# A change to a kernel

A Trainium2 kernel in raw Bass for eight cores. Each change is traced through the code before it is run; then its result is given, and at the end why.

## The inputs

From the reference program:

~~~python
kernel_name = 'mk_seq_postln_d4_jaxref_r8_7d17a3'
~~~

The reference program's inputs, by name, type and shape, before any split over the cores:

~~~text
L0_attn_x: float32 [16, 256, 128]
L0_attn_Wq: float32 [128, 128]
L0_attn_bq: float32 [128]
L0_attn_Wdown: float32 [128, 32]
L0_attn_bdown: float32 [32]
L0_attn_Wup: float32 [32, 256]
L0_attn_bup: float32 [256]
L0_attn_Wout: float32 [128, 128]
L0_attn_bout: float32 [128]
L0_ffn_wg1: float32 [128, 32]
L0_ffn_bg1: float32 [32]
L0_ffn_wg2: float32 [32, 8]
L0_ffn_w_in: float32 [8, 128, 256]
L0_ffn_w_out: float32 [8, 256, 128]
L1_attn_w_down_q: float32 [64, 128]
L1_attn_w_down_kv: float32 [64, 128]
L1_attn_w_up_q: float32 [1024, 64]
L1_attn_w_up_k: float32 [1024, 64]
L1_attn_w_up_v: float32 [1024, 64]
L1_attn_w_out: float32 [128, 1024]
L1_attn_ln_scale: float32 [128]
L1_attn_ln_bias: float32 [128]
L1_ffn_g_shared: float32 [128]
L1_ffn_W1_s: float32 [2, 128, 512]
L1_ffn_b1_s: float32 [2, 512]
L1_ffn_W2_s: float32 [2, 512, 128]
L1_ffn_b2_s: float32 [2, 128]
L1_ffn_g_routed: float32 [128]
L1_ffn_W1_r: float32 [8, 128, 512]
L1_ffn_b1_r: float32 [8, 512]
L1_ffn_W2_r: float32 [8, 512, 128]
L1_ffn_b2_r: float32 [8, 128]
L1_ffn_centroids: float32 [128, 8]
L2_attn_in_proj_w: float32 [512, 128]
L2_attn_conv_w: float32 [256, 4]
L2_attn_conv_b: float32 [256]
L2_attn_x_proj_w: float32 [40, 256]
L2_attn_dt_proj_w: float32 [256, 8]
L2_attn_dt_proj_b: float32 [256]
L2_attn_A_log: float32 [256, 16]
L2_attn_D: float32 [256]
L2_attn_out_proj_w: float32 [128, 256]
L2_ffn_shared_w1: float32 [512, 128]
L2_ffn_shared_w2: float32 [128, 512]
L2_ffn_experts_w1: float32 [8, 512, 128]
L2_ffn_experts_w2: float32 [8, 128, 512]
L2_ffn_gate_w: float32 [8, 128]
L3_attn_Wq: float32 [128, 128]
L3_attn_bq: float32 [128]
L3_attn_Wk: float32 [128, 128]
L3_attn_bk: float32 [128]
L3_attn_Wv: float32 [128, 128]
L3_attn_bv: float32 [128]
L3_attn_Wo: float32 [128, 128]
L3_attn_bo: float32 [128]
L3_ffn_w_gate: float32 [352, 128]
L3_ffn_w_up: float32 [352, 128]
L3_ffn_w_down: float32 [128, 352]
~~~

## The kernel

This version passes the check below. Parts that the changes do not touch are left out, as marked.

~~~python
from collections import namedtuple
from contextlib import ExitStack
import concourse.bass as bass
from concourse import mybir
F32, F32R, BF16 = mybir.dt.float32, mybir.dt.float32r, mybir.dt.bfloat16
ALU = mybir.AluOpType
ACT = mybir.ActivationFunctionType
AX = mybir.AxisListType
P = 128
NCORES = 8
SEQS, T, D = 16, 256, 128
S = SEQS // NCORES
NTOK = S * T
KC = T // P
NTILE = NTOK // P
# ... lines 16 to 19 left out
class Room(ExitStack):
# ... lines 21 to 23 left out
    def __call__(self, name, shape, dt=F32):
        return self.enter_context(self.nc.sbuf_tensor(f"{self.tag}_{name}", shape, dt, side=self.side))
class Chain:
    def __init__(self, eng, sem):
        self.eng, self.sem, self.k = eng, sem, 0
# ... lines 29 to 32 left out
def mm3(nc, out, wh, wl, xh, xl, start=True, stop=True):
    nc.tensor.matmul(out, wh, xh, start=start, stop=False)
    nc.tensor.matmul(out, wl, xh, start=False, stop=False)
    return nc.tensor.matmul(out, wh, xl, start=False, stop=stop)
class Tail:
# ... lines 38 to 41 left out
        def sem(name):
            return prog.semaphore(f"{room.tag}_{name}{s}")
# ... lines 44 to 60 left out
    def dve_low(self, dve):
        dve.wait_ge(self.xh_kept, 1)
        self.nc.vector.tensor_tensor(self.prog.XL[:, self.cols], self.turn_ps, self.prog.XH[:, self.cols].bitcast(F32),
# ... lines 64 to 67 left out
    def act(self, act):
        act.wait_ge(self.xt_ps, 1)
        act.activation(self.prog.XH[:, self.cols], self.turn_ps, ACT.Copy).then_inc(self.xh_kept, 1)
    def pe(self, pe):
        pe.wait_ge(self.x_done, 1)
        for t in range(KC):
            m = self.nc.tensor.transpose(self.turn_ps[:, t * P:(t + 1) * P], self.x[:, t, :], self.prog.idF[:])
        m.then_inc(self.xt_ps, 1)
class Program:
# ... lines 77 to 79 left out
    def build(self):
        nc = self.nc
        with ExitStack() as c:
            self.X = c.enter_context(nc.sbuf_tensor("X", [P, NTILE, D], F32))
            self.XH = c.enter_context(nc.sbuf_tensor("XH", [P, NTOK], F32R))
            self.XL = c.enter_context(nc.sbuf_tensor("XL", [P, NTOK], F32R))
            self.idF = c.enter_context(nc.sbuf_tensor("idF", [P, P], F32))
# ... lines 87 to 96 left out
            f0_setup, f0 = self.mixture(f0_room, "mlp", ACT.Gelu, 0, 2, turned=False)
# ... lines 98 to 102 left out
            f1_setup, f1 = self.mixture(f1_room, "sigmoid", ACT.Gelu, 2, 4, rms=True, biases=True)
# ... lines 104 to 110 left out
            f2_setup, f2 = self.mixture(f2_room, "logits", ACT.Silu, 1, 4, high_by="vector")
# ... lines 112 to 163 left out
    def load_x(self, first):
        nc, I = self.nc, self.ins
# ... lines 166 to 168 left out
        def sync(sp):
            sp.dma_start(xt_in, I["xt"]).then_inc(xt_loaded, 16)
            first.sync(sp)
            sp.dma_start(self.idF[:], I["ident"]).then_inc(self.x_loaded, 16)
# ... lines 173 to 177 left out
        def scalar(act):
            act.wait_ge(xt_loaded, 16)
            act.activation(self.XH[:], xt_in, ACT.Copy).then_inc(x_high, 1)
            first.scalar(act)
        def vector(dve):
            dve.wait_ge(x_high, 1)
            dve.tensor_tensor(self.XL[:], xt_in, self.XH[:].bitcast(F32), ALU.subtract).then_inc(self.x_low, 1)
            first.vector(dve)
        return Engines(sync, gpsimd, scalar, first.tensor, vector)
    def head_attention(self, sb):
        nc, I, ps = self.nc, self.ins, self.ps
        H, DH, DL = 16, 8, 32
        SCALE = 1.0 / float(DH) ** 0.5
        def sem(name):
            return self.semaphore("a0_" + name)
# ... lines 193 to 209 left out
        def setup_scalar(act):
            act.wait_ge(w_loaded, 32)
            act.activation(wh[:], w_in[:], ACT.Copy)
            act.activation(uh[:], up_in[:], ACT.Copy).then_inc(split, 1)
# ... lines 214 to 218 left out
        def main(load):
# ... lines 220 to 268 left out
            def scalar(act, ahead):
                load.scalar(act)
                act.wait_ge(loaded, LOADED)
                for s in range(S):
                    act.wait_ge(lat_ps[s], 1)
                    act.activation(lat_h[s][:], bB[s][0:DL, 0:T], ACT.Identity, bias=vec[0:DL, 2:3]).then_inc(lat_half[s], 1)
                for s in range(S):
                    act.wait_ge(v_ps[s], 1)
                    act.activation(qkv[s][:, 2, :], bB[s][:, T:2 * T], ACT.Identity, bias=vec[:, 5:6]).then_inc(v_done[s], 1)
                for s in range(S):
                    for t in range(KC):
                        act.wait_ge(tok_ps[s], t + 1)
                        act.activation(tok[s][:, t, 0:2, :, :].rearrange("p k h d -> p (k h d)"),
                                       (bA, bC)[t][s][:, 0:2 * D], ACT.Copy).then_inc(tok_kept[s], 1)
                for s in range(S):
                    for t in range(KC):
                        act.wait_ge(vtok_ps[s], t + 1)
                        act.activation(tok[s][:, t, 2, :, :].rearrange("p h d -> p (h d)"),
                                       (bA, bC)[t][s][:, 2 * D:3 * D], ACT.Copy).then_inc(vtok_kept[s], 1)
                ahead(act)
                for s in range(S):
                    for t in range(KC):
                        act.wait_ge(shifted[s], t + 1)
                        act.activation(pe_[s][:, t, :, :], s_[s][:, t, :, :], ACT.Exp, scale=SCALE).then_inc(exp_done[s], 1)
                for s in range(S):
                    act.wait_ge(ont_ps[s], 1)
                    act.activation(ot[s][:], bB[s][:, 0:T], ACT.Copy).then_inc(ont_kept[s], 1)
                for s in range(S):
                    tail[s].act(act)
            def tensor(pe, ahead):
# ... lines 299 to 302 left out
                for s in range(S):
                    xh, xl = self.XH[:, s * T:(s + 1) * T], self.XL[:, s * T:(s + 1) * T]
                    mm3(nc, bB[s][0:DL, 0:T], wh[:, 2 * D:NW], wl[:, 2 * D:NW], xh, xl).then_inc(lat_ps[s], 1)
                for s in range(S):
                    xh, xl = self.XH[:, s * T:(s + 1) * T], self.XL[:, s * T:(s + 1) * T]
                    mm3(nc, bA[s][:, 0:T], wh[:, 0:D], wl[:, 0:D], xh, xl)
                    mm3(nc, bA[s][:, T:2 * T], wh[:, D:2 * D], wl[:, D:2 * D], xh, xl).then_inc(q_ps[s], 1)
                for s in range(S):
                    pe.wait_ge(lat_split[s], 1)
                    for r, o_ in enumerate((bC[s][:, 0:T], bC[s][:, T:2 * T], bB[s][:, T:2 * T])):
                        m = mm3(nc, o_, uh[:, r * D:(r + 1) * D], ul[:, r * D:(r + 1) * D], lat_h[s][:], lat_l[s][:])
# ... lines 314 to 317 left out
                for s in range(S):
                    pe.wait_ge(qk_done[s], 2)
                    for t in range(KC):
                        for k in range(2):
                            m = nc.tensor.transpose((bA, bC)[t][s][:, k * D:(k + 1) * D], qkv[s][:, k, t * P:(t + 1) * P],
                                                    self.idF[:])
                        m.then_inc(tok_ps[s], 1)
                for s in range(S):
                    pe.wait_ge(v_done[s], 1)
                    for t in range(KC):
                        pe.wait_ge(tok_kept[s], t + 1)
                        nc.tensor.transpose((bA, bC)[t][s][:, 2 * D:3 * D], qkv[s][:, 2, t * P:(t + 1) * P],
                                            self.idF[:]).then_inc(vtok_ps[s], 1)
                for s in range(S):
                    pe.wait_ge(on_done[s], KC)
                    for t in range(KC):
                        m = nc.tensor.transpose(bB[s][:, t * P:(t + 1) * P],
                                                on[s][:, t, :, :].rearrange("p h d -> p (h d)"), self.idF[:])
# ... lines 336 to 384 left out
                        link(v.tensor_reduce(o[s][:, t, :, :],
                                             prod[s][:, t, :].rearrange("p (h d g) -> p h d g", h=H, d=DH), AX.X, ALU.add))
                        v.tensor_tensor(on[s][:, t, :, :], o[s][:, t, :, :],
                                        rec[s][:, t, :].unsqueeze(2).broadcast_to([P, H, DH]), ALU.mult).then_inc(on_done[s], 1)
                for s in range(S):
                    tail[s].dve_stats(dve, link)
                for s in range(S):
                    tail[s].dve_norm(dve)
                for s in range(S):
                    tail[s].dve_low(dve)
            return Engines(sync, gpsimd, scalar, tensor, vector)
        return setup, main
    def mixture(self, sb, router, act_fn, n_shared, ht, rms=False, biases=False, turned=True,
                high_by="scalar"):
        nc, I, ps, tag = self.nc, self.ins, self.ps, sb.tag
        NR = 8
        NE = n_shared + NR
# ... lines 402 to 416 stand in the diff
        rank = sb("rank", [P, NR])
        sel = sb("sel", [2 * GK, NR * P], F32R)
        G = sb("G", [P, NTILE, 2, GK])
        w_in = sb("w_in", [P, RAW, 2 * H])
        w_h, w_l = sb("w_h", [P, WR, 2 * H], F32R), sb("w_l", [P, WR, 2 * H], F32R)
        loads = [(wr_in, "wr"), (rank, "rank")]
        if router == "mlp":
            wg2, bg1 = sb("wg2", [32, NR]), sb("bg1", [32, 1])
            loads += [(wg2, "wg2"), (bg1, "bg1")]
        if biases:
            b1, b2 = sb("b1", [P, NE * ht]), sb("b2", [NE, P])
            loads += [(b1, "b1"), (b2, "b2")]
        if rms:
            gains = sb("gains", [P, 2])
            loads += [(gains, "gains")]
        first_loaded = [sem(f"first_expert_loaded{k}") for k in range(RAW)]
        wr_loaded, sel_loaded, wr_high, first_high, g_set = (sem("router_loaded"), sem("selectors_loaded"), sem("router_high"),
# ... lines 434 to 440 left out
        def setup_scalar(act):
            for e in range(EARLY):
                act.wait_ge(first_loaded[e], 16)
                act.activation(w_h[:, e, :], w_in[:, e, :], ACT.Copy).then_inc(first_high, 1)
            act.wait_ge(wr_loaded, 16 * len(loads))
            act.activation(wrh[:], wr_in[:], ACT.Copy).then_inc(wr_high, 1)
        def setup_vector(dve):
# ... lines 448 to 450 left out
            dve.wait_ge(wr_loaded, 16 * len(loads))
            nc.vector.tensor_copy(wrh[:], wr_in[:]).then_inc(wr_high, 1)
        def setup_gpsimd(pool):
            pool.dma_start(sel[:], I[f"{tag}_sel"]).then_inc(sel_loaded, 16)
            for e in range(EARLY):
                pool.wait_ge(first_high, e + 1)
                pool.tensor_tensor(w_l[:, e, :], w_in[:, e, :], w_h[:, e, :].bitcast(F32), ALU.subtract)
            pool.memset(G[:], 0.0).then_inc(g_set, 1)
            if n_shared:
                pool.wait_ge(g_set, 1)
                pool.memset(G[:, :, 0, 0:n_shared], 1.0)
            pool.wait_ge(wr_high, 1)
            pool.tensor_tensor(wrl[:], wr_in[:], wrh[:].bitcast(F32), ALU.subtract)
            pool.wait_ge(sel_loaded, 16)
        setup = Engines(setup_sync, setup_gpsimd, *((idle, idle, setup_vector) if high_by == "vector" else
                                                    (setup_scalar, idle, idle)))
        def main():
# ... lines 468 to 474 stand in the diff
                hid_r = sb("hid_r", [32, NB])
            if biases:
                gt = sb("gt", [NE, NB])
            if rms:
                st, mv, ve, rs, xn = (sb("st", [P, NTILE, 6]), sb("mv", [P, NTILE, 2]), sb("ve", [P, NTILE]),
                                      sb("rs", [P, NTILE]), sb("xn", [P, NTILE, D]))
                RH, RL = sb("RH", [P, 2, NB], F32R), sb("RL", [P, 2, NB], F32R)
            tail = [Tail(self, sb, s, ps[bH[s]][:, 0:T], ps[bH[s]][:, T:2 * T], gain=2.0 if rms else 1.0) for s in range(S)]
            hid_ps, hid_kept, v_ps = sem("router_hidden"), sem("router_hidden_kept"), sem("logits_ready")
            shifted, exp_done, g_done, once = sem("logits_shifted"), sem("scores_ready"), sem("gates_ready"), sem("dve_chain")
            gt_ps, gt_high, gt_low, bias_ps = sem("gatesT_ready"), sem("gates_high"), sem("gates_low"), sem("gated_biases")
            w_loaded = [sem(f"expert_loaded{k}") for k in range(RAW)]
            w_high, w_low = sem("expert_high"), sem("expert_low")
            gbc_ps, gbc_kept = sem("gate_broadcast"), sem("gate_kept")
            h_ps, h_act, h_high, h_split, o_ps, o_read = (sem("hidden_ready"), sem("hidden_activated"), sem("hidden_high"),
                                                          sem("hidden_split"), sem("out_step"), sem("out_gated"))
            acc_done, last_gated = sem("acc_done"), sem("last_expert_gated")
            if rms:
                sse, rrs, rn_done, rnt_ps, rh_done, rl_done = (sem("mean_squares"), sem("rms_rstd"), sem("rms_ready"),
                                                               sem("rmsT_ready"), sem("rms_high"), sem("rms_low"))
            def acc_count(r):
                return r + 1 if n_shared == 0 else r + 2
            def gate_at(r):
# ... lines 498 to 503 stand in the diff
                if rms:
                    g = 0 if e < n_shared else 1
                    return RH[:, g, :], RL[:, g, :]
                return self.XH[:], self.XL[:]
            def sync(sp, ahead):
                ahead(sp, slice(1, None))
                for e in range(RAW, NE):
                    if e - RAW >= EARLY:
                        sp.wait_ge(w_low, e - RAW - EARLY + 1)
                    sp.dma_start(w_in[:, e % RAW, :], I[f"{tag}_w"][e * P:(e + 1) * P, :]).then_inc(w_loaded[e % RAW], 16)
                ahead(sp, slice(1))
            def gpsimd(pool, ahead):
                def low(e):
                    pool.wait_ge(w_high, e - EARLY + 1)
                    pool.tensor_tensor(w_l[:, e % WR, :], w_in[:, e % RAW, :], w_h[:, e % WR, :].bitcast(F32),
                                       ALU.subtract).then_inc(w_low, 1)
                if rms:
                    pool.wait_ge(sse, 1)
                    pool.tensor_tensor(rs[:], ve[:], self.mhalf[:, 0:NTILE], ALU.pow).then_inc(rrs, 1)
                for e in range(NE):
# ... lines 524 to 526 left out
                    if acc_count(r) > 1 and 0 <= r < NR - 1:
                        pool.wait_ge(o_read, r + 1)
                        pool.wait_ge(acc_done, acc_count(r) - 1)
                        pool.tensor_tensor(acc[:], acc[:], tmp[:, r % 2, :], ALU.add).then_inc(acc_done, 1)
                    for k in range(e * ht, (e + 1) * ht):
                        ahead(pool, pieces(k))
                    if e == NE - EARLY - 1:
                        ahead(pool, slice(1))
                for s in range(S):
                    tail[s].pool(pool)
            def scalar(act, ahead):
                def split(e):
                    if e >= RAW:
                        act.wait_ge(w_loaded[e % RAW], 16 * (e // RAW))
                    if e >= WR:
                        act.wait_ge(o_ps, (e - WR + 1) * ht)
                    act.activation(w_h[:, e % WR, :], w_in[:, e % RAW, :], ACT.Copy).then_inc(w_high, 1)
                if router == "mlp":
                    act.wait_ge(hid_ps, 1)
                    act.activation(hid_r[:], ps[bR][0:32, :], ACT.Gelu, bias=bg1[:, 0:1]).then_inc(hid_kept, 1)
                act.wait_ge(shifted, 1)
                act.activation(te[:], ta[:], ACT.Sigmoid if router == "sigmoid" else ACT.Exp).then_inc(exp_done, 1)
# ... lines 549 to 562 stand in the diff
                        m = act.activation(gst_hi[GK:2 * GK, :], ps[bR][GK:2 * GK, :], ACT.Copy)
                        if biases:
                            m = act.activation(gt[:], ps[bR][0:NE, :], ACT.Copy)
                        m.then_inc(gt_high, 1)
                    for r in range(NR):
                        if gate_at(r) == k:
# ... lines 569 to 575 stand in the diff
                    if n_shared and k == n_shared * ht + LAG - 1:
                        if biases:
                            act.wait_ge(bias_ps, 1)
                        else:
                            act.wait_ge(o_ps, n_shared * ht)
                        act.activation(acc[:], ps[bO[0]][:], ACT.Copy).then_inc(acc_done, 1)
                ahead(act, slice(1))
                for s in range(S if turned else 0):
                    tail[s].act(act)
            def tensor(pe, ahead):
                if router == "mlp":
# ... lines 587 to 603 stand in the diff
                    if j == 0:
                        if e >= EARLY:
                            pe.wait_ge(w_low, e - EARLY + 1)
# ... lines 607 to 613 stand in the diff
                def gates_turned():
                    pe.wait_ge(g_done, 1)
                    for t in range(NTILE):
                        m = nc.tensor.transpose(ps[bR][0:2 * GK, t * P:(t + 1) * P], G[:, t, :, :].rearrange("p u k -> p (u k)"),
                                                self.idF[:])
                    m.then_inc(gt_ps, 1)
# ... lines 620 to 630 stand in the diff
                    pe.wait_ge(h_split, k + 1)
                    first, final = j == 0, j == ht - 1
                    if r < 0:
                        bank, first = bO[0], k == 0
                        final = k == n_shared * ht - 1 and not biases
                    else:
                        bank = bO[(r + (n_shared > 0)) % 2]
                        if first and r == 1 and n_shared:
                            pe.wait_ge(acc_done, 1)
                        elif first and r >= 2:
                            pe.wait_ge(o_read, r - 1)
                    s = slice(H + j * P, H + (j + 1) * P)
                    mm3(nc, ps[bank][:], w_h[:, e % WR, s], w_l[:, e % WR, s], hh[:, k % HR, :], hl[:, k % HR, :],
                        start=first, stop=final).then_inc(o_ps, 1)
                    if biases and k == n_shared * ht - 1:
                        pe.wait_ge(gt_high, 1)
                        nc.tensor.matmul(ps[bank][:], b2[:], gt[:], start=False, stop=True).then_inc(bias_ps, 1)
                for k in range(NU + LAG):
                    if k < NU:
                        hidden(k)
                    if k == GT:
                        gates_turned()
                    for r in range(NR):
                        if gate_at(r) == k:
                            gate(r)
                    if k >= LAG:
                        outward(k - LAG)
                    if k == NU - 1:
                        ahead(pe, slice(1))
                pe.wait_ge(acc_done, acc_count(NR - 2))
                for s in range(S):
                    pe.wait_ge(last_gated, s + 1)
                    for t in range(KC):
                        cols = slice(s * T + t * P, s * T + (t + 1) * P)
                        out = tail[s].out_ps[:, t * P:(t + 1) * P]
                        nc.tensor.matmul(out, acc[:, cols], self.idF[:], start=True, stop=False)
                        m = nc.tensor.matmul(out, tmp[:, (NR - 1) % 2, cols], self.idF[:], start=False, stop=True)
                    m.then_inc(tail[s].y_ps, 1)
                for s in range(S if turned else 0):
                    tail[s].pe(pe)
            def vector(dve, ahead):
                v = nc.vector
                link = Chain(dve, once)
                def wide(m):
                    return m[:].unsqueeze(2).broadcast_to([P, NTILE, NR])
                def choose(vals, out):
                    link(v.tensor_reduce(m1[:], vals[:], AX.X, ALU.max))
                    link(v.tensor_tensor(tb_[:], vals[:], wide(m1), ALU.is_equal))
                    link(v.tensor_tensor(tb_[:], tb_[:], rank[:].unsqueeze(1).broadcast_to([P, NTILE, NR]), ALU.mult))
                    link(v.tensor_reduce(m2[:], tb_[:], AX.X, ALU.max))
# ... lines 681 to 687 stand in the diff
                        link(v.tensor_copy(V[:], logits))
                        link(v.tensor_reduce(m1[:], V[:], AX.X, ALU.max))
                        m = v.tensor_tensor(ta[:], V[:], wide(m1), ALU.subtract)
                    m.then_inc(shifted, 1)
                def choose_first():
                    dve.wait_ge(exp_done, 1)
                    if router == "mlp":
                        link(v.tensor_reduce(m1[:], te[:], AX.X, ALU.add))
                        link(v.reciprocal(m2[:], m1[:]))
                        link(v.tensor_tensor(te[:], te[:], wide(m2), ALU.mult))
                    choose(V if router == "logits" else te, s1)
                def choose_second():
                    vals = V if router == "logits" else te
                    link(v.scalar_tensor_tensor(ta[:].rearrange("p t r -> p (t r)"), s1[:].rearrange("p t r -> p (t r)"), -3e38,
                                                vals[:].rearrange("p t r -> p (t r)"), ALU.mult, ALU.add))
                    choose(ta, s2)
                    link(v.tensor_tensor(s1[:], s1[:], s2[:], ALU.add))
                def set_gates():
                    link(v.tensor_tensor(ta[:], te[:], s1[:], ALU.mult))
                    if router != "mlp":
                        link(v.tensor_reduce(m1[:], (te if router == "sigmoid" else ta)[:], AX.X, ALU.add))
# ... lines 709 to 713 left out
                def low_gates():
                    dve.wait_ge(gt_high, 1)
                    v.tensor_tensor(gst[GK:2 * GK, :], ps[bR][GK:2 * GK, :], gst_hi[GK:2 * GK, :].bitcast(F32),
                                    ALU.subtract).then_inc(gt_low, 1)
                def gated(r):
                    dve.wait_ge(gbc_kept, r + 1)
                    dve.wait_ge(o_ps, (n_shared + r + 1) * ht)
                    out = acc[:] if acc_count(r) == 1 else tmp[:, r % 2, :]
                    if r >= 2 and acc_count(r - 2) > 1:
                        dve.wait_ge(acc_done, acc_count(r - 2))
                    src = ps[bO[(r + (n_shared > 0)) % 2]]
                    if r == NR - 1:
                        for s in range(S):
                            cols = slice(s * T, (s + 1) * T)
                            v.tensor_tensor(out[:, cols], src[:, cols], gsb[:, r % 2, cols], ALU.mult).then_inc(last_gated, 1)
                        return
                    v.tensor_tensor(out, src[:], gsb[:, r % 2, :], ALU.mult).then_inc(o_read, 1)
                    if acc_count(r) == 1:
                        dve.wait_ge(o_read, r + 1)
                        dve.sem_inc(acc_done, 1)
                def gate_experts(k):
                    for r in range(NR):
                        if gated_at(r) == k:
# ... lines 737 to 743 stand in the diff
                    link(v.tensor_tensor(st[:, :, 0], mv[:, :, 0], mv[:, :, 0], ALU.mult))
                    v.tensor_tensor(ve[:], ve[:], st[:, :, 0], ALU.add).then_inc(sse, 1)
                keep_logits()
                if rms:
                    dve.wait_ge(rrs, 1)
                    for t in range(NTILE):
                        m = v.tensor_scalar(xn[:, t, :], self.X[:, t, :], rs[:, t:t + 1], None, ALU.mult)
                    m.then_inc(rn_done, 1)
                choose_first()
# ... lines 753 to 766 stand in the diff
                    if k == n_shared:
                        choose_second()
                    if k == n_shared + 1:
                        set_gates()
                    if k == GT:
                        low_gates()
                    ahead(dve, pieces(k))
                    if k == NU - 1:
                        gate_experts(k)
                ahead(dve, slice(1))
                for s in range(S):
                    tail[s].dve_stats(dve, link)
                for s in range(S):
                    tail[s].dve_norm(dve)
                for s in range(S if turned else 0):
                    tail[s].dve_low(dve)
            return Engines(sync, gpsimd, scalar, tensor, vector)
        return setup, main
    def latent_attention(self, sb):
        nc, I, ps = self.nc, self.ins, self.ps
# ... lines 787 to 790 left out
        HPB = 4
# ... lines 792 to 802 left out
        def sem(name):
            return self.semaphore("a1_" + name)
# ... lines 805 to 808 left out
        sel = sb("sel", [P, HPB, T])
# ... lines 810 to 813 left out
        def setup_sync(sp):
            for n in range(NUP):
                sp.dma_start(up_in[:, n, :], I["a1_up"][:, n * WU:(n + 1) * WU]).then_inc(up_loaded[n], 16)
            for dst, src in ((wd_in, "a1_wd"), (wout, "a1_wout"), (ln, "a1_ln"), (cs, "a1_cs"), (sel, "a1_sel")):
                sp.dma_start(dst[:], I[src]).then_inc(loaded, 16)
        def setup_scalar(act):
            for n in range(NUP):
                act.wait_ge(up_loaded[n], 16)
                act.activation(UH[:, n, :], up_in[:, n, :], ACT.Copy).then_inc(up_high, 1)
            act.wait_ge(loaded, 80)
            act.activation(wdh[:], wd_in[:], ACT.Copy).then_inc(wd_high, 1)
# ... lines 825 to 837 left out
        def main():
            st, mv, ve, rs = sb("st", [P, NTILE, 6]), sb("mv", [P, NTILE, 2]), sb("ve", [P, NTILE]), sb("rs", [P, NTILE])
            hh, hl = sb("hh", [P, NTOK], F32R), sb("hl", [P, NTOK], F32R)
# ... lines 841 to 852 left out
            xn, hf = pt[:, 0, :], pt[:, 1, :]
# ... lines 854 to 891 left out
            def gpsimd(pool, ahead):
                pool.wait_ge(ve_done, 1)
                pool.tensor_tensor(rs[:], ve[:], self.mhalf[:, 0:NTILE], ALU.pow).then_inc(rs_done, 1)
# ... lines 895 to 915 left out
            def scalar(act, ahead):
                for j in range(0, RQK, HPB // HPC):
                    act.activation(KH[:, j:j + HPB // HPC, :, :].rearrange("p j u t -> p (j u) t"), sel[:], ACT.Copy)
                for i in range(S):
                    act.wait_ge(hf_done, i + 1)
                    act.activation(hh[:, i * T:(i + 1) * T], hf[:, i * T:(i + 1) * T], ACT.Copy).then_inc(hh_done, 1)
                for i in range(S):
                    act.wait_ge(c_ps, i + 1)
                    act.activation(C[:, :, i * T:(i + 1) * T], ps[bLAT[i]][:].rearrange("p (r t) -> p r t", r=2),
                                   ACT.Copy).then_inc(ch_done, 1)
                def exp(n):
# ... lines 927 to 929 left out
                    act.activation(pt[:, n % NP, :], ps[bST[n % 2]][:], ACT.Exp, scale=SCALE).then_inc(exp_done, 1)
                def high(g, r):
# ... lines 932 to 935 left out
                    for u, rows in enumerate(HEAD_ROWS):
                        h = act.activation((QH, KH)[r][rows, g % RQK, u, :], qk[rows, m % RT, :], ACT.Copy)
                    h.then_inc(hi_done, 1)
                    if r:
                        if g >= RKC:
                            act.wait_ge(klow_done, g - RKC + 1)
                        act.activation(kc[:, g % RKC, :], qk[:, m % RT, :], ACT.Copy).then_inc(kc_done, 1)
                def turned(w):
# ... lines 944 to 948 left out
                    act.activation(ot[:, j:j + 2, :], ps[bOT[i]][:].rearrange("p (j t) -> p j t", j=2),
                                   ACT.Copy).then_inc(ot_kept, 1)
                act.wait_ge(zeroed, 2)
                for c in range(STEPS):
# ... lines 953 to 961 left out
                    if batch_at(c) is not None:
# ... lines 963 to 967 left out
                        for u, rows in enumerate(MAX_ROWS):
                            m = act.activation(QL[rows, j:j + 2, u, :], ps[bM][0:MR, 0:T].unsqueeze(1).broadcast_to([MR, 2, T]),
                                               ACT.Copy)
                        m.then_inc(nm_kept, 1)
                    for i, k, half in values_at(c):
# ... lines 973 to 976 left out
                        act.activation(va[:, k, half * 8:(half + 1) * 8, 0:DH], ps[bank][:].rearrange("p (h d) -> p h d", d=DH),
                                       ACT.Copy).then_inc(v_kept, 1)
# ... lines 979 to 987 left out
            def tensor(pe, ahead):
                issued = {"values": 0, "turns": 0}
                pe.wait_ge(xn_done, 1)
                for t in range(NTILE):
                    m = nc.tensor.transpose(ps[bPRE][:, t * P:(t + 1) * P], xn[:, t * P:(t + 1) * P], self.idF[:])
                m.then_inc(xnt_ps, 1)
                for i in range(S):
                    pe.wait_ge(hl_done, i + 1)
                    cols = slice(i * T, (i + 1) * T)
                    for r in range(2):
                        w = slice(r * P, (r + 1) * P)
                        m = mm3(nc, ps[bLAT[i]][:, r * T:(r + 1) * T], wdh[:, w], wdl[:, w], hh[:, cols], hl[:, cols])
# ... lines 1000 to 1012 left out
                def values(i, k, half):
# ... lines 1014 to 1016 left out
                    elif half:
# ... lines 1018 to 1039 left out
                def turn_maxima(b):
                    pe.wait_ge(max_done, HPB * (b + 1))
                    for t in range(KC):
                        m = nc.tensor.transpose(ps[bM][0:MR, t * P:(t + 1) * P], negm[:, b, t, :], self.idF[:])
                    m.then_inc(nm_ps, 1)
                def scores(g, u):
# ... lines 1046 to 1052 left out
                    for k in range(KC):
                        out, kt = ps[bST[n % 2]][:, k * T:(k + 1) * T], slice(k * P, (k + 1) * P)
                        m = mm3(nc, out, KH[:, j, u, kt], KL[:, j, kt], QH[:, j, u, :], QL[:, j, u, :])
# ... lines 1056 to 1069 left out
                def turn_heads(w):
# ... lines 1071 to 1079 left out
                    for e in range(2):
                        j = 2 * w % NJ + e
                        for t in range(KC):
                            m = nc.tensor.transpose(ps[bOT[i]][:, e * T + t * P:e * T + (t + 1) * P],
                                                    o[:, t, 2 * j:2 * j + 2, :].rearrange("p h d -> p (h d)"), self.idF[:])
# ... lines 1085 to 1134 left out
            def vector(dve, ahead):
                v = nc.vector
                link = Chain(dve, chain)
                self.norm_stats(link, self.X, st, mv, ve[:], NTILE, LN_EPS).then_inc(ve_done, 1)
                dve.wait_ge(rs_done, 1)
                for t in range(NTILE):
                    m = v.tensor_scalar(xn[:, t * P:(t + 1) * P], self.X[:, t, :], mv[:, t, 0:1], rs[:, t:t + 1], ALU.subtract, ALU.mult)
                m.then_inc(xn_done, 1)
                dve.wait_ge(xnt_ps, 1)
                for i in range(S):
                    cols = slice(i * T, (i + 1) * T)
                    v.tensor_scalar(hf[:, cols], ps[bPRE][:, cols], ln[:, 0:1], ln[:, 1:2], ALU.mult, ALU.add).then_inc(hf_done, 1)
                for i in range(S):
                    cols = slice(i * T, (i + 1) * T)
                    dve.wait_ge(hh_done, i + 1)
                    v.tensor_tensor(hl[:, cols], hf[:, cols], hh[:, cols].bitcast(F32), ALU.subtract).then_inc(hl_done, 1)
# ... lines 1151 to 1216 left out
    def selective_scan(self, sb):
        nc, I, ps = self.nc, self.ins, self.ps
        NST, KCONV, NCH = 16, 4, 2
        NB = NTOK
        NQ = NST * NCH
        RA, RD, RH, RC = 6, 3, 4, 3
        DT = slice(64, 96)
        def sem(name):
            return self.semaphore("m2_" + name)
        w_in, wh, wl = sb("w_in", [P, 4 * P]), sb("wh", [P, 4 * P], F32R), sb("wl", [P, 4 * P], F32R)
        xp_w, dt_w, out_w = sb("xp_w", [P, NCH, P]), sb("dt_w", [P, NCH * P]), sb("out_w", [P, NCH, D])
        sel = sb("sel", [64, 2 * NST * P], F32R)
# ... lines 1229 to 1236 left out
        def setup_scalar(act):
            act.wait_ge(w_loaded, 16)
            act.activation(wh[:], w_in[:], ACT.Copy).then_inc(w_high, 1)
        def setup_gpsimd(pool):
            pool.dma_start(sel[:], I["m2_sel"]).then_inc(sel_loaded, 16)
# ... lines 1242 to 1246 left out
        def main():
            sz, xt, delta, dx, cv = (sb(n, [P, NCH, NB]) for n in ("sz", "xt", "delta", "dx", "cv"))
            bc, bc_hi, dbl = sb("bc", [64, NB], F32R), sb("bc_hi", [64, NB], F32R), sb("dbl", [P, NB])
            ab, en, rl, one, lw = (sb(n, [P, NCH, NB]) for n in ("abs", "en", "relu", "one", "log"))
            dA, dbu, h, hc, cs = (sb(n, [P, k, NB]) for n, k in (("dA", RA), ("dbu", RD), ("h", RH), ("hc", RC), ("cs", 2)))
            y = sb("gated", [P, NCH, NB])
# ... lines 1253 to 1266 left out
            def gpsimd(pool, ahead):
                ahead(pool)
                for q in range(NQ):
# ... lines 1270 to 1274 left out
                    pool.tensor_tensor(hc[:, q % RC, :], h[:, q % RH, :], cs[:, n % 2, :], ALU.mult).then_inc(hc_done, 1)
                for s in range(S):
                    tail[s].pool(pool)
            def scalar(act, ahead):
# ... lines 1279 to 1281 left out
                for k in range(NCH):
                    act.wait_ge(conv_done, k + 1)
                    act.activation(xt[:, k, :], cv[:, k, :], ACT.Silu, bias=cvec[:, k, 0:1]).then_inc(xt_done, 1)
                act.wait_ge(dbl_ps, 1)
                act.activation(dbl[DT, :], ps[bDBL][DT, :], ACT.Copy).then_inc(dt_kept, 1)
                act.activation(bc[0:32, :], ps[bDBL][0:32, :], ACT.Copy)
                act.activation(bc_hi[32:64, :], ps[bDBL][32:64, :], ACT.Copy).then_inc(bc_kept, 1)
                act.activation(am[:, 0, :], a_log[:, 0, :], ACT.Exp)
                ahead(act)
                for k in range(NCH):
                    act.wait_ge(dp_ps, k + 1)
                    act.activation(ab[:, k, :], ps[bDP[k]][:], ACT.Abs, bias=cvec[:, k, 1:2]).then_inc(ab_done, 1)
                for k in range(NCH):
                    act.wait_ge(ab_done, k + 1)
                    act.activation(en[:, k, :], ab[:, k, :], ACT.Exp, scale=-1.0).then_inc(en_done, 1)
                for k in range(NCH):
                    act.activation(rl[:, k, :], ps[bDP[k]][:], ACT.Relu, bias=cvec[:, k, 1:2]).then_inc(rl_done, 1)
                for k in range(NCH):
                    act.wait_ge(en_done, k + 1)
                    act.activation(lw[:, k, :], en[:, k, :], ACT.Ln, bias=1.0).then_inc(lw_done, 1)
                act.activation(am[:, 1, :], a_log[:, 1, :], ACT.Exp).then_inc(a_exp, 1)
                act.wait_ge(a_neg, 1)
                for q in range(NQ):
# ... lines 1305 to 1309 left out
                    act.activation(dA[:, q % RA, :], delta[:, k, :], ACT.Exp, scale=am[:, k, n:n + 1]).then_inc(dA_done, 1)
                    if k == 0:
# ... lines 1312 to 1314 left out
                        act.activation(cs[:, n % 2, :], ps[bC[n % 2]][:], ACT.Copy).then_inc(c_kept, 1)
                for s in range(S):
                    tail[s].act(act)
            def tensor(pe, ahead):
                for bank, k in ((bX[0], 0), (bX[1], 1), (bZ[0], 2), (bZ[1], 3)):
                    s = slice(k * P, (k + 1) * P)
                    mm3(nc, ps[bank][:], wh[:, s], wl[:, s], self.XH[:], self.XL[:]).then_inc(xz_ps, 1)
# ... lines 1322 to 1331 left out
                def broadcast(n):
                    if n >= 2:
                        pe.wait_ge(dbu_done, 2 * n - 2)
                    elif n == 1:
                        pe.wait_ge(bc_kept, 1)
                    nc.tensor.matmul(ps[bB[n % 2]][:], sel[:, n * P:(n + 1) * P], bc[:], start=True, stop=True).then_inc(b_ps, 1)
                    if n >= 2:
                        pe.wait_ge(c_kept, n - 1)
                    nc.tensor.matmul(ps[bC[n % 2]][:], sel[:, (NST + n) * P:(NST + n + 1) * P], bc[:], start=True,
# ... lines 1341 to 1344 left out
                for q in range(NQ):
# ... lines 1346 to 1349 left out
                    nc.tensor.matmul(ps[bY[k]][:], self.idF[:], hc[:, q % RC, :], start=(n == 0),
# ... lines 1351 to 1361 left out
            def vector(dve, ahead):
# ... lines 1363 to 1406 left out
                for q in range(NQ):
# ... lines 1408 to 1411 left out
                    if q >= RH:
                        dve.wait_ge(hc_done, q - RH + 1)
                    for s in range(S):
                        r = slice(s * T, (s + 1) * T)
                        m = v.tensor_tensor_scan(h[:, q % RH, r], dA[:, q % RA, r], dbu[:, q % RD, r], 0.0, ALU.mult, ALU.add)
# ... lines 1417 to 1433 left out
    def window_attention(self, sb):
        nc, I, ps = self.nc, self.ins, self.ps
# ... lines 1436 to 1439 left out
        def sem(name):
            return self.semaphore("a3_" + name)
# ... lines 1442 to 1455 left out
        def setup_scalar(act):
            act.wait_ge(w_loaded, 16)
            act.activation(wh[:], w_in[:], ACT.Copy).then_inc(w_high, 1)
# ... lines 1459 to 1465 left out
        def main():
# ... lines 1467 to 1495 left out
            def scalar(act, ahead):
                for s in range(S):
                    act.wait_ge(qk_ps[s], 1)
                    act.activation(q[s][:], bA[s][:, 0:T], ACT.Identity, bias=vec[:, 0:1])
                    act.activation(kp[s][:, W - 1:], bA[s][:, T:2 * T], ACT.Identity, bias=vec[:, 1:2]).then_inc(qk_kept[s], 1)
                for s in range(S):
                    act.wait_ge(v_ps[s], 1)
                    act.activation(vp[s][:, W - 1:], bB[s][:, 0:T], ACT.Identity, bias=vec[:, 2:3]).then_inc(v_kept[s], 1)
                for s in range(S):
                    act.wait_ge(shifted[s], 1)
                    act.activation(e[s][:], e[s][:], ACT.Exp, scale=SCALE).then_inc(exp_done[s], 1)
                ahead(act)
            def tensor(pe, ahead):
                ahead(pe)
                for s in range(S):
                    xh, xl = self.XH[:, s * T:(s + 1) * T], self.XL[:, s * T:(s + 1) * T]
                    mm3(nc, bA[s][:, 0:T], wh[:, 0:D], wl[:, 0:D], xh, xl)
                    mm3(nc, bA[s][:, T:2 * T], wh[:, D:2 * D], wl[:, D:2 * D], xh, xl).then_inc(qk_ps[s], 1)
                for s in range(S):
                    xh, xl = self.XH[:, s * T:(s + 1) * T], self.XL[:, s * T:(s + 1) * T]
                    mm3(nc, bB[s][:, 0:T], wh[:, 2 * D:], wl[:, 2 * D:], xh, xl).then_inc(v_ps[s], 1)
# ... lines 1517 to 1521 left out
                for s in range(S):
                    pe.wait_ge(den_done[s], 1)
                    for t in range(KC):
                        mm = nc.tensor.matmul(bD[s][:, t * H:(t + 1) * H], den[s][:, t * P:(t + 1) * P], self.idF[:, 0:P:DH],
                                              start=True, stop=True)
                    mm.then_inc(dent_ps[s], 1)
                for s in range(S):
                    pe.wait_ge(rec_done[s], 1)
                    for t in range(KC):
                        mm = nc.tensor.matmul(bD[s][:, T + t * P:T + (t + 1) * P],
                                              recw[s][:, t, :, :].rearrange("p h d -> p (h d)"), self.idF[:],
# ... lines 1533 to 1583 left out
    def fp4_mlp(self, sb):
        nc, I, ps = self.nc, self.ins, self.ps
# ... lines 1586 to 1596 left out
        def sem(name):
            return self.semaphore("f3_" + name)
# ... lines 1599 to 1606 left out
        am, sc, rsc = (both(sb, n, [P, NH // BL]) for n in ("absmax", "scale", "rscale"))
# ... lines 1608 to 1684 left out
        def main():
# ... lines 1686 to 1713 left out
            def scalar(act, ahead):
# ... lines 1715 to 1717 left out
                act.activation(wg[:], ps[1][:, 0:NIP], ACT.Copy)
                act.activation(wu[:], ps[2][:, 0:NIP], ACT.Copy)
                act.activation(wd[:], ps[3][:, 0:NIP].rearrange("p (c d) -> p c d", c=NCH), ACT.Copy).then_inc(w_kept, 1)
                def input_turned(s):
                    act.wait_ge(xqt_ps[s], 1)
                    act.activation(xqt[s][:], bank[s][0][:, 0:T], ACT.Copy).then_inc(xqt_kept[s], 1)
# ... lines 1724 to 1736 left out
                for s in range(S):
                    act.wait_ge(hqt_ps[s], 1)
                    act.activation(hqt[s][:, 0:2, :], bank[s][0][:].rearrange("p (c t) -> p c t", c=2), ACT.Copy)
                    act.activation(hqt[s][:, 2, :], bank[s][1][:, 0:T], ACT.Copy).then_inc(hqt_kept[s], 1)
            def tensor(pe, ahead):
                for k in range(3):
                    for j in range(NCH):
                        col = slice((k * NCH + j) * P, (k * NCH + j + 1) * P)
                        m = nc.tensor.transpose(ps[k + 1][:, j * P:(j + 1) * P], wq[:, col], self.idF[:])
                m.then_inc(w_t, 1)
                def turn_input(s):
                    pe.wait_ge(q_done[s], 1)
                    for t in range(KC):
                        m = nc.tensor.transpose(bank[s][0][:, t * P:(t + 1) * P], xq[s][:, t, :], self.idF[:])
# ... lines 1751 to 1765 left out
                for s in range(S):
                    pe.wait_ge(q_done[s], 2)
                    for k in range(NCH):
                        for t in range(KC):
                            o_ = bank[s][k // 2][:, (k % 2) * T + t * P:(k % 2) * T + (t + 1) * P]
                            m = nc.tensor.transpose(o_, hq[s][:, t, k * P:(k + 1) * P], self.idF[:])
# ... lines 1772 to 1817 left out
def layout_weights(inp):
# ... lines 1819 to 1847 left out
    for tag, shared in (("f0", 0), ("f1", 2), ("f2", 1)):
        a[tag + "_rank"] = np.broadcast_to(np.arange(8, 0, -1).astype(np.float32), (P, 8))
        sel = np.zeros((2, 32, 8, P), np.float32)
        for r in range(8):
            sel[:, shared + r, r] = 1
        a[tag + "_sel"] = sel.reshape(64, 8 * P)
# ... lines 1854 to 1875 left out
    sel = np.zeros((P, 4, T), np.float32)
    for n in range(4):
        sel[(P // 2 if n % 2 == 0 else 0) + n, n] = 1
    a["a1_sel"] = sel
# ... lines 1880 to 1887 left out
    sel = np.zeros((64, 32, P), np.float32)
    for n in range(32):
        sel[n, n] = sel[32 + n, n] = 1
    halves = lambda w: w.reshape(2, P, -1).transpose(1, 0, 2)
    a["m2_xp"], a["m2_dt"], a["m2_sel"] = xp, dtw, sel.reshape(64, -1)
# ... lines 1893 to 1918 left out
~~~

## The check

Each version is built for the chip and then run in the instruction-level simulator with its race detector on. The run must end, and the outputs must be finite and agree with the reference within bounds. A version can fail by a data race, a semaphore race, a deadlock, NaN or inf, wrong values, a read of memory that it has not written, or a refusal by the build. The simulator fills memory that was never written with NaN and refuses most reads of bytes that still belong to an earlier tile.

## Change 1, to the kernel above

~~~diff
--- before.py
+++ after.py
@@ -402,15 +402,16 @@
         H = ht * P
         NU = NE * ht
         NB = NTOK
-        HP, HR = 3, 4
+        HP, HR = 4, 4
         small = H <= 2 * P
         RAW, WR = (4, 4) if small else (3, 3)
         EARLY = WR - 1
-        LAG = 2
+        LAG = 3
         GT = 3 if n_shared == 0 else n_shared * ht - 1
         GK = 32
         R = 32 if router == "mlp" else NR
-        bH, bO, bG, bR = (0, 1, 2), (3, 4), (5, 6), 7
+        bH, bO, bG, bR = (0, 1, 2, 6), (3, 4), 5, 7
+        bV = bG if router == "mlp" else bR
         def sem(name):
             return self.semaphore(f"{tag}_{name}")
         wr_in, wrh, wrl = sb("wr_in", [P, R]), sb("wrh", [P, R], F32R), sb("wrl", [P, R], F32R)
@@ -468,7 +469,6 @@
             V, ta, te, tb_, s1, s2 = (sb(n, [P, NTILE, NR]) for n in ("V", "ta", "te", "tb", "s1", "s2"))
             m1, m2 = sb("m1", [P, NTILE]), sb("m2", [P, NTILE])
             gst, gst_hi = sb("gst", [2 * GK, NB], F32R), sb("gst_hi", [2 * GK, NB], F32R)
-            hf = sb("hf", [P, HP, NB])
             hh, hl = sb("hh", [P, HR, NB], F32R), sb("hl", [P, HR, NB], F32R)
             gsb, tmp, acc = sb("gsb", [P, 2, NB]), sb("tmp", [P, 2, NB]), sb("acc", [P, NB])
             if router == "mlp":
@@ -498,6 +498,8 @@
                 return max((n_shared + r) * ht, GT + 1 + r)
             def gated_at(r):
                 return min(max((n_shared + r + 1) * ht - 1 + LAG, gate_at(r)), NU - 1)
+            def rounded_by_scalar(k):
+                return ht == 4 and k % ht == 3
             def pieces(k):
                 return slice(k // 3, k // 3 + 1) if k and k % 3 == 0 else slice(0)
             def x_parts(e):
@@ -549,14 +551,17 @@
                 if rms:
                     act.wait_ge(rnt_ps, 1)
                     for g in range(2):
-                        act.activation(RH[:, g, :], ps[bG[0]][:], ACT.Copy, scale=gains[:, g:g + 1]).then_inc(rh_done, 1)
+                        act.activation(RH[:, g, :], ps[bG][:], ACT.Copy, scale=gains[:, g:g + 1]).then_inc(rh_done, 1)
                 for k in range(NU):
                     e, j = divmod(k, ht)
                     act.wait_ge(h_ps, k + 1)
-                    if k >= HP:
-                        act.wait_ge(h_split, k - HP + 1)
-                    act.activation(hf[:, k % HP, :], ps[bH[k % HP]][:], act_fn,
-                                   bias=b1[:, k:k + 1] if biases else 0.0).then_inc(h_act, 1)
+                    hidden = ps[bH[k % HP]][:]
+                    act.activation(hidden, hidden, act_fn, bias=b1[:, k:k + 1] if biases else 0.0).then_inc(h_act, 1)
+                    if rounded_by_scalar(k):
+                        act.wait_ge(h_act, k + 1)
+                        if k >= HR:
+                            act.wait_ge(o_ps, k - HR + 1)
+                        act.activation(hh[:, k % HR, :], hidden, ACT.Copy).then_inc(h_high, 1)
                     if k == GT:
                         act.wait_ge(gt_ps, 1)
                         act.activation(gst[0:GK, :], ps[bR][0:GK, :], ACT.Copy)
@@ -569,7 +574,7 @@
                             act.wait_ge(gbc_ps, r + 1)
                             if r >= 2:
                                 act.wait_ge(o_read, r - 1)
-                            act.activation(gsb[:, r % 2, :], ps[bG[r % 2]][:], ACT.Copy).then_inc(gbc_kept, 1)
+                            act.activation(gsb[:, r % 2, :], ps[bG][:], ACT.Copy).then_inc(gbc_kept, 1)
                     if j == min(2, ht - 1) and e + EARLY < NE:
                         split(e + EARLY)
                     ahead(act, pieces(k))
@@ -587,17 +592,17 @@
                     mm3(nc, ps[bR][0:32, :], wrh[:], wrl[:], self.XH[:], self.XL[:]).then_inc(hid_ps, 1)
                     pe.wait_ge(hid_kept, 1)
                     for t in range(NTILE):
-                        m = nc.tensor.matmul(ps[bG[1]][:, t * NR:(t + 1) * NR], hid_r[:, t * P:(t + 1) * P], wg2[:],
+                        m = nc.tensor.matmul(ps[bV][:, t * NR:(t + 1) * NR], hid_r[:, t * P:(t + 1) * P], wg2[:],
                                              start=True, stop=True)
                 else:
                     for t in range(NTILE):
                         tile = slice(t * P, (t + 1) * P)
-                        m = mm3(nc, ps[bG[1]][:, t * NR:(t + 1) * NR], self.XH[:, tile], self.XL[:, tile], wrh[:], wrl[:])
+                        m = mm3(nc, ps[bV][:, t * NR:(t + 1) * NR], self.XH[:, tile], self.XL[:, tile], wrh[:], wrl[:])
                 m.then_inc(v_ps, 1)
                 if rms:
                     pe.wait_ge(rn_done, 1)
                     for t in range(NTILE):
-                        m = nc.tensor.transpose(ps[bG[0]][:, t * P:(t + 1) * P], xn[:, t, :], self.idF[:])
+                        m = nc.tensor.transpose(ps[bG][:, t * P:(t + 1) * P], xn[:, t, :], self.idF[:])
                     m.then_inc(rnt_ps, 1)
                 def hidden(k):
                     e, j = divmod(k, ht)
@@ -607,7 +612,7 @@
                         if rms and e in (0, n_shared):
                             pe.wait_ge(rl_done, 1 if e == 0 else 2)
                     if k >= HP:
-                        pe.wait_ge(h_act, k - HP + 1)
+                        pe.wait_ge(h_split, k - HP + 1)
                     s = slice(j * P, (j + 1) * P)
                     xh, xl = x_parts(e)
                     mm3(nc, ps[bH[k % HP]][:], w_h[:, e % WR, s], w_l[:, e % WR, s], xh, xl).then_inc(h_ps, 1)
@@ -620,11 +625,11 @@
                 def gate(r):
                     if r == 0:
                         pe.wait_ge(gt_low, 1)
-                    if r >= 2:
-                        pe.wait_ge(gbc_kept, r - 1)
-                    elif rms and r == 0:
+                    if r >= 1:
+                        pe.wait_ge(gbc_kept, r)
+                    elif rms:
                         pe.wait_ge(rl_done, 2)
-                    nc.tensor.matmul(ps[bG[r % 2]][:], sel[:, r * P:(r + 1) * P], gst[:], start=True, stop=True).then_inc(gbc_ps, 1)
+                    nc.tensor.matmul(ps[bG][:], sel[:, r * P:(r + 1) * P], gst[:], start=True, stop=True).then_inc(gbc_ps, 1)
                 def outward(k):
                     e, j = divmod(k, ht)
                     r = e - n_shared
@@ -681,7 +686,7 @@
                     link(v.tensor_tensor(out[:], tb_[:], wide(m2), ALU.is_equal))
                 def keep_logits():
                     dve.wait_ge(v_ps, 1)
-                    logits = ps[bG[1]][:, 0:NTILE * NR].rearrange("p (t r) -> p t r", t=NTILE)
+                    logits = ps[bV][:, 0:NTILE * NR].rearrange("p (t r) -> p t r", t=NTILE)
                     if router == "sigmoid":
                         m = v.tensor_copy(ta[:], logits)
                     else:
@@ -737,7 +742,7 @@
                             gated(r)
                 def rms_low(g):
                     dve.wait_ge(rh_done, 2)
-                    v.scalar_tensor_tensor(RL[:, g, :], ps[bG[0]][:], gains[:, g:g + 1], RH[:, g, :].bitcast(F32),
+                    v.scalar_tensor_tensor(RL[:, g, :], ps[bG][:], gains[:, g:g + 1], RH[:, g, :].bitcast(F32),
                                            ALU.mult, ALU.subtract).then_inc(rl_done, 1)
                 if rms:
                     link(self.norm_stats(link, self.X, st, mv, ve[:], NTILE, 1.1920929e-07))
@@ -753,14 +758,18 @@
                 if rms:
                     rms_low(0)
                 for k in range(NU):
-                    dve.wait_ge(h_act, k + 1)
-                    if k >= HR:
-                        dve.wait_ge(o_ps, k - HR + 1)
-                    v.tensor_copy(hh[:, k % HR, :], hf[:, k % HP, :]).then_inc(h_high, 1)
+                    hidden = ps[bH[k % HP]][:]
+                    if not rounded_by_scalar(k):
+                        dve.wait_ge(h_act, k + 1)
+                        if k >= HR:
+                            dve.wait_ge(o_ps, k - HR + 1)
+                        v.tensor_copy(hh[:, k % HR, :], hidden).then_inc(h_high, 1)
                     if k < NU - 1:
                         gate_experts(k)
                     dve.wait_ge(h_high, k + 1)
-                    v.tensor_tensor(hl[:, k % HR, :], hf[:, k % HP, :], hh[:, k % HR, :].bitcast(F32),
+                    if rounded_by_scalar(k) and k >= HR:
+                        dve.wait_ge(o_ps, k - HR + 1)
+                    v.tensor_tensor(hl[:, k % HR, :], hidden, hh[:, k % HR, :].bitcast(F32),
                                     ALU.subtract).then_inc(h_split, 1)
                     if k == 0 and rms:
                         rms_low(1)
~~~

### Trace

1. Hunks in order.
- Constants: HP 3→4, LAG 2→3, bH=(0,1,2,6), one gate bank bG=5, bV = 5 for "mlp" and 7 otherwise.
- `hf` is removed from SBUF.
- `rounded_by_scalar(k)` is new: true for `ht == 4` and k%4 == 3.
- rms: RH is read from bank 5.
- ACT loop: the activation runs in place in the hidden bank; for k%4==3 it also writes `hh` and increments `h_high`; the wait on `h_split` goes.
- gsb is filled from bank 5.
- Router logits go to bV; the rms transposes go to bank 5.
- PE hidden(k) waits `h_split` instead of `h_act`.
- gate(r) waits `gbc_kept >= r`.
- keep_logits reads the new bank bV; rms_low still reads bank 5.
- DVE loop: the `hh` copy is conditional, and `hl` reads PSUM, with an extra `o_ps` wait.

2. Constants per room. f0: n_shared 0, ht 2, NU 16, GT 3. f1: 2, 4, 40, 7. f2: 1, 4, 36, 3. So scalar rounding occurs only in f1 and f2, at k=3, 7, 11 and so on. The tails use `bH[0]` and `bH[1]`, still banks 0 and 1.

3. Operand legality. ACT reads and writes PSUM in fp32, which the Trainium skill's PSUM page allows. `hl` takes one PSUM tensor input (`hidden`) and one SBUF input (`hh`), within VectorE's limit of one tensor input from PSUM. Pool does not touch these banks. All eight banks are used once: 0,1,2,6 / 3,4 / 5 / 7. Removing `hf` frees space. This closes.

4. Is a hidden bank overwritten early? PE hidden(4) goes to bank 0 and waits `h_split >= 1`, which is the completion of DVE's `hl` for k=0. That `hl` follows `h_high >= 1` and DVE's own copy in a strict FIFO. For k=7, hidden(7) reuses bank 6 after `h_split >= 4`; `hl` of k=3 waited `h_high >= 4`, whose only available contributors are copies 0, 1, 2 and ACT's k=3, since ACT's k=7 needs hidden(7). The last hidden in f2, k=35, waits `h_split >= 32`. Bank reuse closes.

5. Logits in bank 7 (f1, f2). PE writes it, `v_ps`, DVE keep_logits reads it. gates_turned writes bank 7 only after `g_done`, which DVE raises in set_gates, after keep_logits. For f0, logits in bank 5 precede gate(0), which waits `gt_low` from DVE. In f1, the rms transposes sit in bank 5; RH (ACT) and RL (DVE) read them; gate(0) waits `rl_done >= 2`, and rms_low waited `rh_done >= 2`. These close.

6. The single gate bank. gate(1) waits `gbc_kept >= 1`, ACT's copy of gate 0. gate(7) waits 7. gsb slot r%2 is still protected by `o_read >= r-1`. Does it cycle? In f0, r=4 falls at k=8: PE runs hidden(8), gate(4) after `gbc_kept >= 4` (ACT at k=7), then outward(5). ACT waits `o_read >= 3`, from gated(2) at DVE k=8, which needs `o_ps >= 6`, that outward(5). PE does not need ACT there, so it moves on.

7. LAG 3 against HR 4. At PE step k, hidden(k) precedes outward(k-3). DVE's copy for k waits `o_ps >= k-3`, outward(k-4), issued at PE step k-1. ACT's rounding at k=7 waits `o_ps >= 4`, outward(3) at PE step 6. The accumulator copy in f2 is at ACT k=6 and waits `o_ps >= 4`, outward(3), also step 6; f1 at k=10 waits `bias_ps` from outward(7), step 10. No cycle appears.

8. `hh` slot reuse by ACT: slot 3 at k=7 needs outward(3) complete, and outward(3) itself waited `h_split >= 4`, so DVE's reading of the old slot is over. The slot data closes.

9. Now the semaphore `h_high`. Formerly only DVE incremented it. Now ACT increments it for k%4==3: `act.activation(hh[:, k % HR, :], hidden, ACT.Copy).then_inc(h_high, 1)`; DVE does so for the others: `v.tensor_copy(hh[:, k % HR, :], hidden).then_inc(h_high, 1)`. DVE waits `dve.wait_ge(h_high, k + 1)` for every k. Can ACT's increment for k=3 arrive before DVE's for k=2?

10. Followed in f2. ACT at k=3 needs `h_ps >= 4`, `h_act >= 4` (its own increments), and no `o_ps` wait since 3 < HR. PE issues hidden(0) to hidden(3) with no `h_split` wait, because `if k >= HP` starts at 4; outward(0) and gates_turned come after hidden(3) in step 3. ACT's printed loop for k=0,1,2 has activations and `split(2)` at j=2, with no `o_ps` wait as 2 < WR=3; `pieces` is empty there. Its GT wait stands after the rounding at k=3. Nothing there awaits DVE's copies 0, 1 or 2.

11. DVE meanwhile has choose_first before the loop, then choose_second at k=1 and set_gates at k=2, each a chain of dependent instructions. So ACT's k=3 increment may come at any point. With DVE copies 0 and 1 done and ACT's k=3 done, `h_high` is 3. DVE then issues copy 2 and waits `h_high >= 3`, which is already met without that copy. Likewise the wait for 1 at k=0 may be met by ACT. In f1 the same holds: hidden(0) awaits `rl_done`, which precedes the DVE loop, and GT is 7.

12. Does something else order the read of `hh[2]` after copy 2? The Trainium skill's VectorE page says DRAIN does not make a same-engine read-after-write safe without a semaphore, and `h_high` was that semaphore. No other wait stands between the copy and `hl`. So the wait can be met by different increments, and the `hl` read follows unordered behind it. The pattern repeats at k=7: hidden(7) waits `h_split >= 4` only, leaving DVE's copies 4, 5, 6 open.

13. Weighing. Banks, gate slots, lag and operands close. The mixed increments of `h_high` from ACT and DVE, unordered with each other, let waits for k+1 be met by the wrong one. The resulting unordered read of `hh` is a consequence; the semaphore itself is the first object to be reported. The forecast is a semaphore race on `h_high` in the ht=4 mixtures.

Verdict before the run: it fails with a semaphore race (chance of passing: 5 in 100).

### Result

The version failed with a semaphore race.

~~~text
SemaphoreRace: Activation (I-2844) increments semaphore 138:f1_hidden_high from 3 to 4 and is not ordered after DVE (I-3433)'s wait for it >= 1, which can be met by DVE (I-3431) (incremented it to 1) and also by this update: on hardware the wait may pass after either.
~~~

## Trying a fix

Step 11 found this fault: Activation I-2844 is the k=3 rounding raising `f1_hidden_high` to 4, unordered after DVE I-3431's increment and I-3433's wait for 1. ACT's increment must follow DVE's first k; waiting for `h_high` at k supplies that in f1 and f2 alike.

~~~diff
--- before.py
+++ after.py
@@ -560,4 +560,5 @@
                     if rounded_by_scalar(k):
                         act.wait_ge(h_act, k + 1)
+                        act.wait_ge(h_high, k)
                         if k >= HR:
                             act.wait_ge(o_ps, k - HR + 1)
~~~

Each ACT increment now follows the k increments that earlier DVE waits counted, and DVE's next increment follows its wait for k + 1. The new risk is a cycle: ACT waits for DVE's copy k - 1, which needs `h_act >= k`, earlier outward steps and gates that ACT has already served. No new semaphore is allocated. Left-out `ahead` pieces and a second fault hidden by this race remain the main doubts. Chance of passing: 86 in 100.

The patched version passed the check.

The pass confirms, in the simulator and not on a chip, that the added wait cures the semaphore race. It adds more order than the data needs: ACT's rounding of k and DVE's copy of k-1 use different slots of `hh`, and their overlap is given up. "ACT's increment must follow DVE's first k" is false beyond k=3: at k=7, six counts are DVE's and one is ACT's. No hunk was tested alone.

## Why change 1 failed

The rule: for a wait for at least a count, an increment that the wait did not count is safe when it is ordered after the wait, or after the increments that the wait counted. It races when it is ordered after neither and the wait can also be met by it. Before the change DVE alone incremented `h_high`, so each count stood for one copy in that engine's order.

A chip can be harmed: the Trainium skill's VectorE page says a same-engine read-after-write without a semaphore may read stale data, and an early ACT count leaves the read of `hh` unguarded.

The trace in hindsight. Steps 9 to 12 decided it, and they hold: two incrementers of `h_high`, and a k=3 rounding on ACT held by no DVE copy. Step 10 followed f2, and step 11 extended it to f1 and to the wait for 1 at k=0.

Step 4 holds despite the race: where an earlier wait passes early, DVE's `hl` still reads the bank before `h_split` rises.

The pass of the patched version supports steps 4 to 8 on banks, gate slots and LAG, in the simulator and with the added wait in place. Step 10 rests on printed lines.

To carry over. When a change moves some of a semaphore's increments to a second engine, check for each wait value whether the new increment can arrive before the intended one; if nothing orders them, either order the new increment after the wait or after the increments that the wait counts, or count each engine's increments on its own semaphore.
